# A change to a kernel

A Trainium2 kernel in raw Bass. Each change is traced through the code before it is run; then its result is given, and at the end why.

## The inputs

From the reference program:

~~~python
kernel_name = 'mk_cond_seq_d2_seqx_r4_d7c5d6'
~~~

The reference program's inputs, by name, type and shape:

~~~text
x: float32 [64, 64, 512]
itok_B_17_1546: int32 [64]
itok_B_1_2: int32 [64]
_lenS: int32 [64]
L0_cond_Wq: float32 [512, 512]
L0_cond_Wk: float32 [512, 512]
L0_cond_Wv: float32 [512, 512]
L0_cond_Wp: float32 [512, 512]
L0_cond_bp: float32 [512]
L0_cond_cW1: float32 [512, 2048]
L0_cond_cb1: float32 [2048]
L0_cond_cW2: float32 [2048, 512]
L0_cond_cb2: float32 [512]
L0_cond_mW1: float32 [1024, 2048]
L0_cond_mb1: float32 [2048]
L0_cond_mW2: float32 [2048, 512]
L0_cond_mb2: float32 [512]
L1_cond_W_down: float32 [3, 512, 256]
L1_cond_b_down: float32 [3, 256]
L1_cond_W_up: float32 [3, 256, 512]
L1_cond_b_up: float32 [3, 512]
L1_cond_gamma: float32 [3, 512]
L1_cond_beta: float32 [3, 512]
~~~

## The kernel

This version passes the check below. Parts that the changes do not touch are left out, as marked.

~~~python
from contextlib import ExitStack
import concourse.bass as bass
from concourse import mybir
P = 128
F32 = mybir.dt.float32
F32R = mybir.dt.float32r
I32 = mybir.dt.int32
ALU = mybir.AluOpType
ACT = mybir.ActivationFunctionType
AX_X = mybir.AxisListType.X
B, S, D = 64, 64, 512
H = 4 * D
R, KD = 3, 256
TOK = 512
NT = B * S // TOK
BT = TOK // S
DC = D // P
JH = H // P
NP = TOK // P
SCALE = float(D) ** -0.5
LN_EPS = 1e-5
NS = NT // 2
NQ = JH // 2
OB = (0, 2, 1, 3)
P1, P5, P7, P6, P2, P4, P3 = range(7)
# ... lines 26 to 32 left out
RING = 6
# ... lines 34 to 56 left out
    return 2 * DC * s + sum(pre[:q]) + place - (3 - pre[q])
LATE = B - 2 * BT
# ... lines 59 to 65 stand in the diff
def program(nc, xT, xk, w1c, w1m, w2c, w2m, wqT, wkT, wvT, wp, bias, target, role,
            wd, wu, bd, bu, gamma, beta, out):
# ... lines 68 to 74 left out
    with ctx:
        def sb(name, shape, dt=F32, on=ctx):
            return on.enter_context(nc.sbuf_tensor(name, shape, dt))
        def sem(name):
            return ctx.enter_context(nc.semaphore(name))
        def f32(ap):
            return ap.bitcast(F32)
        def hl(name, shape, on=ctx):
            return sb(name + "_hi", shape, F32R, on), sb(name + "_lo", shape, F32R, on)
        bias_sb = sb("bias_sb", [P, NBIAS])
        ident = sb("ident", [P, P])
        iota_p = sb("iota_p", [P, DC])
        iota_f = sb("iota_f", [P, NSLOT])
        ohb = sb("ohb", [P, DC, B])
        first_t = sb("first_t", [1, NPAIR], I32)
# ... lines 90 to 95 stand in the diff
        warm = sb("gelu_table", [P, 1])
        mx = sb("mx", [P, 1])
# ... lines 98 to 104 left out
        with ExitStack() as l1_rows:
            gam = sb("gam", [P, R, D], on=l1_rows)
            bet = sb("bet", [P, R, D], on=l1_rows)
# ... lines 108 to 113 stand in the diff
        with ExitStack() as at_pre:
# ... lines 115 to 118 left out
        with ExitStack() as sorting:
            role_i = sb("role_i", [B, 1], I32, sorting)
            role_f = sb("role_f", [B, 1], on=sorting)
            batch_f = sb("batch_f", [B, 3], on=sorting)
            group_f = sb("group_f", [B, 1], on=sorting)
            onehot = sb("onehot", [B, NG], on=sorting)
# ... lines 125 to 138 stand in the diff
            empty = sb("empty", [1, NPAIR, 2], on=sorting)
# ... lines 140 to 147 stand in the diff
            rstd = sb("rstd", [P, 2], on=l1_small)
        w2_hi, w2_lo = hl("w2", [P, 2, D])
        with ExitStack() as at_h1:
            h1_tile = sb("h1_tile", [P, DC, TOK], on=at_h1)
        h1_hi, h1_lo = hl("h1", [P, 2, TOK])
        with ExitStack() as at_h2:
            h2_tile = sb("h2_tile", [P, DC, TOK], on=at_h2)
# ... lines 155 to 160 stand in the diff
            wp_lo = sb("wp_lo", [P, DC, D], F32R, at_f2)
        f2 = sb("f2", [P, DC, TOK])
        with ExitStack() as at_wv:
            wv_hl = sb("wv_hi_lo", [P, 2, DC, D], F32R, at_wv)
        with ExitStack() as at_af:
# ... lines 166 to 172 stand in the diff
            t2 = sb("t2_hi_lo", [P, 2, DC, TOK], F32R, at_af)
            x_st = sb("x_st", [P, DC, TOK], on=at_af)
# ... lines 175 to 181 stand in the diff
            t1 = sb("t1_hi_lo", [P, 2, DC, TOK], F32R, at_cf)
            with ExitStack() as at_v:
# ... lines 184 to 192 left out
        def bank(name):
            return ctx.enter_context(nc.psum_tensor(name, [P, 512], F32))
        X = [bank(f"x{c}") for c in range(DC)]
        Y = [bank(f"y{c}") for c in range(DC)]
# ... lines 197 to 204 left out
        sort_bank, slots_bank = X[3], Y[2]
        def s_bank(m):
            return Y[m % 2]
# ... lines 208 to 213 stand in the diff
        w1_hi_s, w1_lo_s = sem("w1_hi_split"), sem("w1_lo_split")
        prod = [sem(f"product_mm_{n}") for n in ("p1", "p5", "p7", "p6", "p2", "p4", "p3")]
        p1_s, sum_s = sem("p1_copied"), sem("block_sums")
        gelu_s, hlo_s = sem("gelu_ready"), sem("h_lo_ready")
        w2_loaded = [sem("w2_loaded0"), sem("w2_loaded1")]
        w2_hi_s, w2_lo_s = sem("w2_hi_split"), sem("w2_lo_split")
        t1_mm, t2_half, t2_mm, part_s = sem("t1_sum_mm"), sem("t2_half_mm"), sem("t2_part_mm"), sem("t2_part_added")
# ... lines 221 to 237 left out
        const_in, const_s, pool_c = sem("constants_loaded"), sem("dve_constants"), sem("pool_constants")
# ... lines 239 to 242 left out
        wa_mm, wa_out, wa_stored = sem("product_mm"), sem("product_out"), [sem("qk_stored"), sem("vp_stored")]
# ... lines 244 to 253 stand in the diff
        last_a = sem("last_first_stored")
        a_stored = [sem(f"first_stored{k}") for k in range(UNROLL)]
        b_stored = [sem(f"second_stored{k}") for k in range(UNROLL)]
# ... lines 257 to 275 left out
        def _(sp):
# ... lines 277 to 284 left out
            sp.dma_start(bias_sb[:], bias).then_inc(const_in, 16)
# ... lines 286 to 291 stand in the diff
            sp.wait_ge(wa_out, 2 * DC)
# ... lines 293 to 308 left out
            def load_w2(Q):
                src = w2m if Q % (2 * NQ) >= NQ else w2c
# ... lines 311 to 354 left out
            def load_z(n, slot):
                batches_ = [batch_of(table, n) for table in (first_t, second_t)]
                if n >= 4:
                    sp.wait_ge(zl_s, n - 3)
                    sp.wait_ge(zf_s, n - 3)
                for k, b in enumerate(batches_):
                    sp.dma_start(zs[:, slot, k, :, :].rearrange("p c s -> p (c s)"),
                                 z_dram[bass.ds(b, 1)].rearrange("o p f -> (o p) f")).then_inc(zl[slot], 16)
            def store_second(n, u):
                b = batch_of(second_t, n)
                dst = out[bass.ds(b, 1)].rearrange("o s d -> (o s) d")
# ... lines 366 to 372 left out
            sp.wait_ge(z2_stored, (NS - 1) * 16)
            sp.wait_ge(prod[P3], (2 * NQ - 1) * NS)
            sp.wait_ge(pre_stored, 32 * (2 * DC * (NS - 1) + 2 * R + 1))
            load_z(0, 0)
            sp.wait_ge(brow_zero, 1)
            sp.dma_start(f32(brow[0:2]).rearrange("p r n -> p (r n)"), bd_dram).then_inc(row_in, 16)
# ... lines 379 to 381 left out
            for h, half in enumerate((wu_hi, wu_lo)):
                sp.dma_start(f32(half[:]).rearrange("p r k n -> p (r k n)"), wu_dram[h]).then_inc(wu_in, 16)
            sp.dma_start(gam[:], gamma.to_broadcast([P, R, D])).then_inc(gb_loaded, 16)
# ... lines 385 to 400 stand in the diff
                if m == 4 + 2 * DC:
                    sp.wait_ge(z2_ready, DC * NS)
                    store_z(NT - 1, h1_tile, last_stored[1])
            store_second(NPAIR - 1, NPAIR - 1)
            for u in range(UNROLL):
                sp.wait_ge(b_stored[u], 16 * ((NPAIR - 1 - u) // UNROLL + 1))
        @block.gpsimd
        def _(pool):
            nc.gpsimd.memset(ident[:], 0.0).then_inc(pool_c, 1)
            nc.gpsimd.memset(before[:], 1.0).then_inc(pool_c, 1)
            nc.gpsimd.memset(mhalf[:], -0.5).then_inc(mhalf_s, 1)
            pool.wait_ge(pool_c, 2)
            pool.wait_ge(mhalf_s, 1)
            nc.gpsimd.affine_select(out=ident[:], in_=ident[:], compare_op=ALU.not_equal, fill=1.0,
                                    base=0, pattern=[[-1, P]], channel_multiplier=1).then_inc(pool_c, 1)
            nc.gpsimd.affine_select(out=before[:], in_=before[:], compare_op=ALU.is_gt, fill=0.0,
                                    base=0, pattern=[[1, B]], channel_multiplier=-1).then_inc(pool_c, 1)
            nc.gpsimd.iota(iota_p[:], pattern=[[P, DC]], base=0, channel_multiplier=1,
                           allow_small_or_imprecise_dtypes=True).then_inc(pool_c, 1)
# ... lines 420 to 425 stand in the diff
            def pass_block(b, src, hi, lo):
                if b:
                    pool.wait_ge(pre_stored, 32 * b)
                pool.dma_start(pre_x[:], src).then_inc(pre_in, 16)
# ... lines 430 to 443 left out
            def pass_up(b):
                flat = wu.rearrange("p r k n -> p (r k n)")
                for i in range(2 * R):
                    cols = slice(i * D, (i + 1) * D)
# ... lines 448 to 452 left out
            for s in range(NS):
# ... lines 454 to 478 left out
                else:
                    pool.wait_ge(prod[P3], last)
                    nc.gpsimd.memset(f32(brow[:]), 0.0).then_inc(brow_zero, 1)
# ... lines 482 to 486 left out
            def inverse_std(n, slot):
                pool.wait_ge(ve_s, n + 1)
                nc.gpsimd.tensor_tensor(rstd[:, slot:slot + 1], veps[:, slot:slot + 1], mhalf[:],
                                        ALU.pow).then_inc(rstd_s, 1)
            def store_first(n, u):
                b = pool.value_load(first_t[0:1, bass.ds(n, 1)], min_val=0, max_val=B - 1)
# ... lines 493 to 502 stand in the diff
            for k, pair in RHS[g % 2].items():
                if i in pair:
                    return k, pair.index(i)
# ... lines 506 to 524 left out
        def _(act):
# ... lines 526 to 543 left out
            def split_a(s, i):
                if s == 0:
                    act.wait_ge(wa_out, DC if i < DC else 2 * DC)
                    src = wr[:, i, :] if i < DC else h1_tile[:, i - DC, :]
                else:
                    k = i % 6
                    act.wait_ge(wa_in[k], 16 * (2 * s - 1 + i // 6 if k < 2 else s))
                    src = wr[:, k, :]
# ... lines 552 to 555 left out
            def split_q(Q, k):
                cols = width(Q // NQ)
                if k in (0, 4, 5):
                    act.wait_ge(raw_in, raw_done(Q))
                else:
                    act.wait_ge(sums_s, 4 * (nth(Q) - 1) + {1: 2, 2: 1, 3: 3, 6: 4}[k])
                ring_hi(ring_q(Q, k), wr[:, FORM[k], cols], cols)
# ... lines 563 to 698 left out
            def output_hi(m):
# ... lines 700 to 703 left out
                t, cols = p // NP, slice(p % NP * P, (p % NP + 1) * P)
# ... lines 705 to 767 left out
            def stage_c(s):
# ... lines 769 to 771 left out
                tail(Q - 1)
                for i in range(9):
                    form(2 * s + 1, i)
# ... lines 775 to 783 stand in the diff
                tail(2 * NQ * s + 2 * NQ - 1)
            def split_z(n, u):
                if n < 2:
                    act.wait_ge(bu_loaded, 16 * R)
# ... lines 788 to 795 stand in the diff
                                               ACT.Identity, bias=bucol[:, bass.ds(r, 1), c])
                ins.then_inc(zf_s, 1)
# ... lines 798 to 804 left out
            for j in (1, 3):
                act.wait_ge(wa_mm, DC + j + 1)
                nc.scalar.copy(h1_tile[:, j, :], Y[j][:]).then_inc(wa_out, 1)
# ... lines 808 to 815 left out
            act.wait_ge(prod[P3], (2 * NQ - 1) * NS)
            act.wait_ge(wd_loaded, 16)
            for j in range(R):
# ... lines 819 to 839 stand in the diff
                          yo[0:S, (NPAIR - 1) % UNROLL, :]).then_inc(last_a, 16)
            act.wait_ge(last_a, 16)
        @block.vector
# ... lines 843 to 849 stand in the diff
            nc.vector.memset(ones2f[:], 1.0).then_inc(ones_s, 1)
# ... lines 851 to 866 left out
            def link(ins):
                did[0] += 1
                ins.then_inc(sort_v, 1)
                dve.wait_ge(sort_v, did[0])
            def sort_groups():
# ... lines 872 to 876 left out
                link(nc.vector.tensor_copy(batch_f[:, 2:3], role_f[:]))
                link(nc.vector.tensor_scalar(group_f[:], batch_f[:, 0:1], float(LATE), float(R), ALU.is_ge, ALU.mult))
                link(nc.vector.tensor_tensor(group_f[:], group_f[:], role_f[:], ALU.add))
# ... lines 880 to 913 stand in the diff
                link(nc.vector.tensor_copy(slots[:].rearrange("o v n k -> o (v n k)"), slots_bank[0:1, 64:64 + 3 * NSLOT]))
                link(nc.vector.tensor_scalar(empty[:], slots[:, 1], -1.0, 1.0, ALU.mult, ALU.add))
# ... lines 916 to 921 left out
                nc.vector.tensor_copy(role_t[:], pick[:, 1]).then_inc(sorted_s, 1)
# ... lines 923 to 932 left out
            def split_a(s, i):
                if s == 0:
                    src = wr[:, i, :] if i < DC else h1_tile[:, i - DC, :]
                else:
                    src = wr[:, i % 6, :]
# ... lines 938 to 940 left out
            def split_q(Q, k):
                cols = width(Q // NQ)
                ring_lo(ring_q(Q, k), wr[:, FORM[k], cols], cols)
# ... lines 944 to 949 left out
            def weight_sums(Q):
                cols = width(Q // NQ)
# ... lines 952 to 968 left out
            def part(Q, i):
# ... lines 970 to 973 left out
                if q:
                    dve.wait_ge(part_s, 4 * (Q - 1) + i + 1)
                    ins = nc.vector.tensor_tensor(f2[:, c, :], bank[:], f2[:, c, :], ALU.add)
                elif g % 2:
                    dve.wait_ge(x2_in, 16 * (s + 1))
                    ins = nc.vector.scalar_tensor_tensor(out=f2[:, c, :], in0=bank[:], scalar=bcol(MB2 + c),
                                                         in1=f2[:, c, :], op0=ALU.add, op1=ALU.add)
                else:
# ... lines 982 to 984 left out
                    ins = nc.vector.tensor_tensor(batches(f2[:, c, :]), batches(bank[:]), target_bias(2 * s + 1, c), ALU.add)
# ... lines 986 to 1029 left out
            def difference(s, i):
                k, h = table(1, i)
                last_part, made = 4 * (2 * NQ * s + NQ - 1), 8 * (2 * s + 1)
                if k == P5:
                    dve.wait_ge(c1_stored[h], 16 * (s + 1))
                    dve.wait_ge(part_s, last_part + 1 + 2 * h)
                if k == P7:
                    dve.wait_ge(c2_stored[h], 16 * (s + 1))
                    dve.wait_ge(part_s, last_part + 2 + 2 * h)
                if k == P6:
                    dve.wait_ge(c2_stored[h + 2], 16 * (s + 1))
                    dve.wait_ge(diff_s, made + differences(RHS[1][P5][h]))
                if k == P4:
                    dve.wait_ge(c1_stored[h + 2], 16 * (s + 1))
                    dve.wait_ge(diff_s, made + differences(RHS[1][P6][h]))
                subtract(k, h)
# ... lines 1046 to 1279 left out
            def stage_c(s):
# ... lines 1281 to 1299 left out
                difference(s, 10)
                form(s, 9)
                difference(s, 11)
# ... lines 1303 to 1324 stand in the diff
                dve.wait_ge(wa_mm, j + 1)
# ... lines 1326 to 1364 left out
            def stats(n, u):
                dve.wait_ge(u_mm, n + 1)
                nc.vector.bn_stats(st6[:], u_ps[u % 4][:]).then_inc(st_s, 1)
            def moments(n, slot):
                nc.vector.bn_aggr(mv[:, slot], st6[:]).then_inc(mv_s, 1)
                dve.wait_ge(mv_s, n + 1)
                nc.vector.tensor_scalar(veps[:, slot:slot + 1], mv[:, slot, 1:2], LN_EPS, None, ALU.add).then_inc(ve_s, 1)
            def of_role(table, r):
                return table[:, bass.ds(r, 1), :].rearrange("p o d -> p (o d)")
            def centre(n, u, r):
                if n == 0:
                    dve.wait_ge(gb_loaded, 32)
                nc.vector.scalar_tensor_tensor(out=yg[:, u % 2, :], in0=u_ps[u % 4][:], scalar=mv[:, u % 2, 0:1],
                                               in1=of_role(gam, r), op0=ALU.subtract, op1=ALU.mult).then_inc(yg_s, 1)
            def scale_shift(n, u, r, reuse):
                if reuse:
                    dve.wait_ge(b_stored[u % 4], (n - u % 4) * (16 // UNROLL))
                dve.wait_ge(yg_s, n + 1)
# ... lines 1383 to 1405 stand in the diff
                    z1_clip(s, 2 * n - 4)
                    z1_clip(s, 2 * n - 3)
                elif n < 4 + DC:
# ... lines 1409 to 1414 stand in the diff
            dve.wait_ge(st_s, NPAIR)
            moments(last, last % 2)
            centre(last, last, r)
            scale_shift(last, last, r, True)
        @block.tensor
        def _(pe):
            def mm3(ps, w, x, first, last, more=False):
                nc.tensor.matmul(ps, w[0], x[0], start=first, stop=False, skip_group_check=more)
                nc.tensor.matmul(ps, w[0], x[1], start=False, stop=False, skip_group_check=more)
                return nc.tensor.matmul(ps, w[1], x[0], start=False, stop=last, skip_group_check=more)
            def halves(tile, k, cols=slice(None)):
                return tile[:, 0, k, cols], tile[:, 1, k, cols]
            def ring(w, k):
                cols = slice(k * P, (k + 1) * P)
# ... lines 1429 to 1468 left out
            def project_v(m):
# ... lines 1470 to 1472 left out
                for k in range(DC):
                    slot = ring_a(s, DC + k) % RING
# ... lines 1475 to 1477 left out
            def scores(m):
                s, p = divmod(m, 2 * NP)
                t, x = ts[p // NP], xs[p // NP]
                cols = slice(p % NP * P, (p % NP + 1) * P)
# ... lines 1482 to 1676 left out
            def tail(Q):
# ... lines 1678 to 1692 left out
            pe.wait_ge(wd_lo_s, R)
            pe.wait_ge(ones_s, 2)
            pe.wait_ge(row_in, 16)
            def pair_role(n):
# ... lines 1697 to 1748 stand in the diff
    import concourse.bacc as bacc
# ... lines 1750 to 1785 left out
~~~

## The check

Each version is built for the chip and then run in the instruction-level simulator with its race detector on. The run must end, and the outputs must be finite and agree with the reference within bounds. A version can fail by a data race, a semaphore race, a deadlock, NaN or inf, wrong values, a read of memory that it has not written, or a refusal by the build. The simulator fills memory that was never written with NaN and refuses most reads of bytes that still belong to an earlier tile.

## Change 1, to the kernel above

~~~diff
--- before.py
+++ after.py
@@ -59,7 +59,9 @@
 NG = 2 * R
 NPAIR = B // 2 + R // 2
 NSLOT = 2 * NPAIR
-SLOTS_KNOWN = 8 + (2 * NG + 3) + NG + 11
+FOURS = B // 4 - 2
+PAIRED = (*range(2), *range(2 * FOURS, NPAIR))
+SLOTS_KNOWN = 8 + 11 + 3 * R + 20
 UNROLL = 4
 CB1, MB1, BP, CB2, MB2 = 0, JH, 2 * JH, 2 * JH + DC, 2 * JH + 2 * DC
 NBIAS = 2 * JH + 3 * DC
@@ -90,6 +92,7 @@
         second_t = sb("second_t", [1, NPAIR], I32)
         role_t = sb("role_t", [1, NPAIR], I32)
         bucol = sb("bucol", [P, R, DC])
+        bdcol = sb("bdcol", [P, R, KD // P])
         mhalf = sb("mhalf", [P, 1])
         ones2f = sb("ones2f", [P, P])
         ones2 = sb("ones2", [P, P], F32R)
@@ -108,6 +111,8 @@
             yo = sb("yo", [P, UNROLL, D], on=l1_rows)
             yg = sb("yg", [P, 2, D], on=l1_rows)
         w1_hi, w1_lo = hl("w1", [P, RING, D])
+        with ExitStack() as at_wr:
+            wf1 = sb("four_weights1", [P, 2, DC, KD], F32R, at_wr)
         wr = sb("w1_blocks", [P, 7, D])
         wd_st = wr[:, 0:6, :].rearrange("p (r h) n -> p r (h n)", h=2)
         w2_st = sb("w2_st", [P, 2, D])
@@ -125,14 +130,20 @@
             before = sb("before", [B, B], on=sorting)
             ones = sb("ones", [B, B], on=sorting)
             even = sb("even", [B, B // 2], on=sorting)
-            flags = sb("flags", [B, B // 2], on=sorting)
-            half = sb("half", [B, NG], on=sorting)
-            count = sb("count", [B, NG], on=sorting)
+            quarter = sb("quarter", [B, B // 4], on=sorting)
+            flags = sb("flags", [B, R, B // 4], on=sorting)
+            below = sb("below", [B, R], on=sorting)
+            fours = sb("fours", [B, 2, R], on=sorting)
+            twos = sb("twos", [B, R], on=sorting)
             spare = sb("spare", [B, R], on=sorting)
-            moved = sb("moved", [B, R], on=sorting)
-            shift = sb("shift", [B, R], on=sorting)
-            start = sb("start", [B, NG], on=sorting)
-            rank_r = sb("rank_r", [B, NG], on=sorting)
+            total = sb("total", [B, R], on=sorting)
+            rest_n = sb("rest_n", [B, R], on=sorting)
+            start = sb("start", [B, 3 * R], on=sorting)
+            step = sb("step", [B, R], on=sorting)
+            early = sb("early", [B, R], on=sorting)
+            back = sb("back", [B, R], on=sorting)
+            over = sb("over", [B, 2, R], on=sorting)
+            rank_r = sb("rank_r", [B, 2, R], on=sorting)
             rank = sb("rank", [B, 1], on=sorting)
             slot1 = sb("slot1", [B, NSLOT], on=sorting)
             slots = sb("slots", [1, 3, NPAIR, 2], on=sorting)
@@ -140,8 +151,6 @@
             fill = sb("fill", [1, 3, NPAIR], on=sorting)
             pick = sb("pick", [1, 3, NPAIR], on=sorting)
         with ExitStack() as l1_small:
-            hs = sb("hs", [P, 2, KD], on=l1_small)
-            ht_hi, ht_lo = hl("ht", [P, 2, KD], l1_small)
             st6 = sb("st6", [P, 6], on=l1_small)
             mv = sb("mv", [P, 2, 2], on=l1_small)
             veps = sb("veps", [P, 2], on=l1_small)
@@ -155,6 +164,8 @@
         h2_hi, h2_lo = hl("h2", [P, 2, TOK])
         pc = sb("p1_copy", [P, 2, TOK])
         with ExitStack() as at_f1:
+            wf0 = sb("four_weights0", [P, 2, DC, KD], F32R, at_f1)
+        with ExitStack() as at_f1:
             wp_hi = sb("wp_hi", [P, DC, D], F32R, at_f1)
         f1 = sb("f1", [P, DC, TOK])
         with ExitStack() as at_f2:
@@ -166,7 +177,7 @@
             zr = sb("z_rest", [P, DC, TOK], on=at_af)
             zc = sb("z_cms", [P, DC, TOK], on=at_af)
             with ExitStack() as at_l1:
-                wd_hi, wd_lo = hl("wd", [P, R, DC, KD], at_l1)
+                wd_hl = sb("wd_hi_lo", [P, R, 2, DC, KD], F32R, at_l1)
                 zs = sb("zs", [P, 4, 2, DC, S], on=at_l1)
                 zf = sb("zf", [P, 4, DC, P], on=at_l1)
             wk_hl = sb("wk_hi_lo", [P, 2, DC, D], F32R, at_af)
@@ -175,7 +186,9 @@
         a_form = sb("a_forms", [P, NF, 2, TOK], F32R)
         with ExitStack() as at_l1:
             wu_hi, wu_lo = hl("wu", [P, R, KD // P, D], at_l1)
-            z_hi, z_lo = hl("z", [P, 2, DC, P], at_l1)
+            z_hi, z_lo = hl("z", [P, 2, DC, 2 * P], at_l1)
+            hs = sb("hs", [P, 2, 2 * KD], on=at_l1)
+            ht_hi, ht_lo = hl("ht", [P, 2, 2 * KD], at_l1)
             brow = sb("brow", [P, R, KD], F32R, at_l1)
         with ExitStack() as at_cf:
             x1 = sb("x1_hi_lo", [P, 2, DC, TOK], F32R, at_cf)
@@ -208,6 +221,16 @@
         def o_bank(h):
             return X[2 + h]
         d_ps, ht_ps, u_ps = Y[0:2], Y[2:4], X
+        wf = (wf0, wf1)
+        wd_hi, wd_lo = wd_hl[:, :, 0], wd_hl[:, :, 1]
+        def hid(n):
+            return n % 2 if n < 2 else (n // 2 + 1) % 2 if n < 2 * FOURS else (n + 1) % 2
+        def alone(n):
+            return n + 1 if n < 2 else n + 1 - 2 * (FOURS - 1)
+        def four_bank(q, m):
+            return (d_ps, ht_ps)[m][hid(2 * q)][:, 0:2 * P]
+        def z_part(tile, n):
+            return tile[:, n // 2 % 2, :, n % 2 * P:(n % 2 + 1) * P]
         raw_in = sem("blocks_loaded")
         wa_in = [sem(f"product_block_loaded{k}") for k in range(6)]
         sums_s = sem("weight_sums")
@@ -244,10 +267,11 @@
         sort_in, sort_v, sort_mm, sorted_s = sem("roles_loaded"), sem("sort_vector"), sem("sort_mm"), sem("order_ready")
         wd_loaded, wd_hi_s, wd_lo_s = sem("down_loaded"), sem("down_hi"), sem("down_lo")
         wu_in = sem("up_halves_in")
-        brow_zero, row_in, bu_loaded = sem("bias_rows_zeroed"), sem("bias_rows_in"), sem("up_bias_loaded")
+        brow_zero, row_in, bu_loaded, bd_loaded = sem("bias_rows_zeroed"), sem("bias_rows_in"), sem("up_bias_loaded"), sem("down_bias_loaded")
         gb_loaded, ones_s, mhalf_s = sem("gamma_beta_loaded"), sem("ones_ready"), sem("minus_half")
         zl = [sem(f"z_loaded{k}") for k in range(4)]
-        zh_s, zl_s, zf_s = sem("z_hi_split"), sem("z_lo_split"), sem("z_plus_bias")
+        zh_s, zl_s, zf_s, zt_s = sem("z_hi_split"), sem("z_lo_split"), sem("z_plus_bias"), sem("z_turned")
+        wf_in = [sem("four_weights_in0"), sem("four_weights_in1")]
         d_mm, hgelu_s, ht_mm, ht_hi_s, ht_lo_s = sem("down_mm"), sem("down_gelu"), sem("ht_mm"), sem("ht_hi_ready"), sem("ht_lo_ready")
         u_mm, st_s, mv_s, ve_s = sem("up_mm"), sem("stats"), sem("mean_var"), sem("var_eps")
         rstd_s, yg_s, yo_s = sem("rstd"), sem("times_gamma"), sem("row_ready")
@@ -286,6 +310,7 @@
             with nc.allow_non_contiguous_dma("a table of 12 columns, once"):
                 for r in range(R):
                     sp.dma_start(bucol[:, r, :], bu[0, r].rearrange("(c p) -> p c", p=P)).then_inc(bu_loaded, 16)
+                    sp.dma_start(bdcol[:, r, :], bd[0, r].rearrange("(c p) -> p c", p=P)).then_inc(bd_loaded, 16)
             sp.dma_start(tgt_i[:], target.to_broadcast([P, B])).then_inc(const_in, 16)
             sp.wait_ge(wa_out, DC)
             sp.dma_start(wa_dram[0:DC].rearrange("j p n -> p j n"), wr[:, 0:DC, :]).then_inc(wa_stored[0], 16)
@@ -385,16 +410,29 @@
             sp.dma_start(bet[:], beta.to_broadcast([P, R, D])).then_inc(gb_loaded, 16)
             for n in range(2):
                 load_z(n + 4, n)
-            def unit(m, u, load):
-                if load:
-                    load_z(m + 6, (u + 2) % 4)
+            def load_weights(q):
+                r = sp.value_load(role_t[0:1, 2 * q:2 * q + 1], min_val=0, max_val=R - 1)
+                if q > 2:
+                    sp.wait_ge(d_mm, 2 * (q - 2) + 2)
+                sp.dma_start(f32(wf[q % 2][:]).rearrange("p h k n -> p (h k n)"),
+                             f32(wd_hl[:, bass.ds(r, 1)]).rearrange("p o h k n -> p (o h k n)")).then_inc(wf_in[q % 2], 16)
+            sp.wait_ge(wd_lo_s, R)
+            load_weights(1)
+            sp.wait_ge(hlo_s, 8 * NQ * NS)
+            load_weights(2)
+            def unit(m, u):
+                for n in (m + 6, m + 7) if m % 2 == 0 else ():
+                    if n < NPAIR:
+                        load_z(n, n % 4)
+                if m % 2 == 0 and m // 2 + 3 < FOURS:
+                    load_weights(m // 2 + 3)
                 if m:
                     store_second(m - 1, u + UNROLL - 1)
             for m in range(NPAIR):
-                if m == 4 * UNROLL + 1:
+                if m == 4 * UNROLL:
                     sp.wait_ge(last_stored[0], 16)
                     sp.wait_ge(last_stored[1], 16)
-                unit(m, m, m + 6 < NPAIR)
+                unit(m, m)
                 if m == 4:
                     sp.wait_ge(z1_ready, DC * NS)
                     store_z(NT - 2, h2_tile, last_stored[0])
@@ -420,6 +458,8 @@
             nc.gpsimd.iota(iota_f[:], pattern=[[1, NSLOT]], base=0, channel_multiplier=0,
                            allow_small_or_imprecise_dtypes=True).then_inc(pool_c, 1)
             nc.gpsimd.iota(even[:], pattern=[[2, B // 2]], base=0, channel_multiplier=0,
+                           allow_small_or_imprecise_dtypes=True).then_inc(pool_c, 1)
+            nc.gpsimd.iota(quarter[:], pattern=[[4, B // 4]], base=0, channel_multiplier=0,
                            allow_small_or_imprecise_dtypes=True).then_inc(pool_c, 1)
             def load_x_halves(t):
                 pool.dma_start(f32(xs[t % 2][:]), x_dram[t].rearrange("h p c n -> p h c n")).then_inc(x_in[t % 2], 16)
@@ -493,10 +533,16 @@
                 dst = out[bass.ds(b, 1)].rearrange("o s d -> (o s) d")
                 pool.wait_ge(yo_s, n + 1)
                 pool.dma_start(dst, yo[0:S, u % UNROLL, :]).then_inc(a_stored[u % UNROLL], 16)
-            inverse_std(0, 0)
-            for n in range(NPAIR - 1):
-                store_first(n, n)
-                inverse_std(n + 1, (n + 1) % 2)
+            for n in range(NPAIR):
+                if n in PAIRED:
+                    inverse_std(n, n % 2)
+                    if n < NPAIR - 1:
+                        store_first(n, n)
+                elif n % 2 == 0:
+                    for i in (n, n + 1):
+                        inverse_std(i, i % 2)
+                    for i in (n, n + 1):
+                        store_first(i, i)
             for u in range(UNROLL):
                 pool.wait_ge(a_stored[u], 16 * ((NPAIR - 2 - u) // UNROLL + 1))
         def table(g, i):
@@ -775,9 +821,9 @@
                 copy_p1(Q)
                 for i in range(9, 12):
                     form(2 * s + 1, i)
+                split_q(Q, P3)
                 for i in range(12, NF):
                     form(2 * s + 1, i)
-                split_q(Q, P3)
             def stage_m(s):
                 for q in range(NQ, 2 * NQ):
                     quad(2 * NQ * s + q)
@@ -788,8 +834,10 @@
                     act.wait_ge(sorted_s, 3)
                 slot = u % 4
                 act.wait_ge(zl[slot], (n - slot) * 8 + 32)
+                if n >= 4:
+                    act.wait_ge(zt_s, n - 3)
                 src = zs[:, slot].rearrange("p k c s -> p c k s")
-                nc.scalar.copy(z_hi[:, u % 2].rearrange("p c (k s) -> p c k s", k=2), src).then_inc(zh_s, 1)
+                nc.scalar.copy(z_part(z_hi, n).rearrange("p c (k s) -> p c k s", k=2), src).then_inc(zh_s, 1)
                 r = act.value_load(role_t[0:1, bass.ds(n, 1)], min_val=0, max_val=R - 1)
                 for c in range(DC):
                     ins = nc.scalar.activation(zf[:, slot, c, :].rearrange("p (k s) -> p k s", k=2), src[:, c],
@@ -819,21 +867,43 @@
                 nc.scalar.copy(wd_hi[:, j].rearrange("p k n -> p (k n)"), wd_st[:, j, :]).then_inc(wd_hi_s, 1)
             split_z(0, 0)
             split_z(1, 1)
-            def gelu_pair(n, slot):
+            def gelu_pair(n):
                 act.wait_ge(d_mm, n + 1)
-                nc.scalar.activation(hs[:, slot, :], d_ps[slot][:, 0:KD], ACT.Gelu).then_inc(hgelu_s, 1)
-            def unit(n, u, z, d):
-                act.wait_ge(ht_mm, n + 1)
-                nc.scalar.copy(ht_hi[:, u % 2, :], ht_ps[u % 2][:, 0:KD]).then_inc(ht_hi_s, 1)
-                if z:
-                    split_z(n + 2, u + 2)
-                if d:
-                    gelu_pair(n + 1, (u + 1) % 2)
-            gelu_pair(0, 0)
-            for n in range(2):
-                unit(n, n, True, True)
-            for n in range(2, NPAIR):
-                unit(n, n, n + 2 < NPAIR, n + 1 < NPAIR)
+                nc.scalar.activation(hs[:, hid(n), 0:KD], d_ps[hid(n)][:, 0:KD], ACT.Gelu).then_inc(hgelu_s, 1)
+            def split_hidden(n):
+                act.wait_ge(ht_mm, alone(n))
+                nc.scalar.copy(ht_hi[:, hid(n), 0:KD], ht_ps[hid(n)][:, 0:KD]).then_inc(ht_hi_s, 1)
+            def gelu_four(q):
+                n = 2 * q
+                if q == 1:
+                    act.wait_ge(bd_loaded, 16 * R)
+                r = act.value_load(role_t[0:1, n:n + 1], min_val=0, max_val=R - 1)
+                for m in range(KD // P):
+                    cols = slice(m * 2 * P, (m + 1) * 2 * P)
+                    act.wait_ge(d_mm, n + m + 1)
+                    bias = bdcol[:, bass.ds(r, 1), m]
+                    nc.scalar.activation(ht_hi[:, hid(n), cols], four_bank(q, m), ACT.Gelu, bias=bias)
+                    nc.scalar.activation(hs[:, hid(n), cols], four_bank(q, m), ACT.Gelu, bias=bias).then_inc(ht_hi_s, 1)
+            def gelu_next(n):
+                if n in PAIRED:
+                    gelu_pair(n)
+                else:
+                    gelu_four(n // 2)
+            gelu_pair(0)
+            for n in range(NPAIR):
+                if n in PAIRED:
+                    split_hidden(n)
+                    if n < 2:
+                        split_z(2 * n + 2, 2 * n + 2)
+                        split_z(2 * n + 3, 2 * n + 3)
+                    elif n == 2 * FOURS + 1:
+                        split_z(NPAIR - 1, NPAIR - 1)
+                    if n + 1 < NPAIR:
+                        gelu_next(n + 1)
+                elif n % 2 == 0:
+                    split_z(n + 4, n + 4)
+                    split_z(n + 5, n + 5)
+                    gelu_next(n + 2)
             b = act.value_load(first_t[0:1, NPAIR - 1:NPAIR], min_val=0, max_val=B - 1)
             act.wait_ge(yo_s, NPAIR)
             act.dma_start(out[bass.ds(b, 1)].rearrange("o s d -> (o s) d"),
@@ -843,7 +913,7 @@
         def _(dve):
             nc.vector.memset(pe_[:], 0.0).then_inc(zero_p, 1)
             nc.vector.memset(ones[:], 1.0).then_inc(const_s, 1)
-            dve.wait_ge(pool_c, 7)
+            dve.wait_ge(pool_c, 8)
             def split_projection(n, lo, hi, src):
                 dve.wait_ge(qw_hi, n + 1)
                 nc.vector.tensor_tensor(lo, src, f32(hi), ALU.subtract).then_inc(qw_lo, 1)
@@ -880,34 +950,55 @@
                 link(nc.vector.tensor_scalar(onehot[:], iota_f[0:B, 0:NG], group_f[:], None, ALU.is_equal))
             def sort_halves():
                 dve.wait_ge(sort_mm, 2)
-                link(nc.vector.tensor_scalar(count[:, 0:R], sort_bank[0:B, NG:NG + R], -1.0, None, ALU.add))
-                for r in range(NG):
-                    if r == R:
-                        link(nc.vector.scalar_tensor_tensor(out=spare[:], in0=half[:, 0:R], scalar=-2.0, in1=count[:, 0:R],
-                                                            op0=ALU.mult, op1=ALU.add))
-                        link(nc.vector.scalar_tensor_tensor(out=count[:, R:NG], in0=spare[:], scalar=1.0,
-                                                            in1=sort_bank[0:B, NG + R:2 * NG], op0=ALU.add, op1=ALU.add))
-                    link(nc.vector.tensor_scalar(flags[:], even[:], count[:, r:r + 1], None, ALU.is_lt))
-                    link(nc.vector.reduce_sum(half[:, r:r + 1], flags[:], AX_X))
+                early_n, late_n = sort_bank[0:B, NG:NG + R], sort_bank[0:B, NG + R:2 * NG]
+                def by_four(n, dst):
+                    link(nc.vector.tensor_scalar(below[:], n, -3.0, None, ALU.add))
+                    link(nc.vector.tensor_tensor(flags[:], quarter[:].unsqueeze(1).to_broadcast([B, R, B // 4]),
+                                                 below[:].unsqueeze(2).to_broadcast([B, R, B // 4]), ALU.is_lt))
+                    link(nc.vector.reduce_sum(dst, flags[:], AX_X))
+                by_four(early_n, fours[:, 0])
+                link(nc.vector.scalar_tensor_tensor(out=spare[:], in0=fours[:, 0], scalar=-4.0, in1=early_n,
+                                                    op0=ALU.mult, op1=ALU.add))
+                link(nc.vector.scalar_tensor_tensor(out=total[:], in0=spare[:], scalar=1.0, in1=late_n,
+                                                    op0=ALU.mult, op1=ALU.add))
+                by_four(total[:], fours[:, 1])
+                link(nc.vector.scalar_tensor_tensor(out=rest_n[:], in0=fours[:, 1], scalar=-4.0, in1=total[:],
+                                                    op0=ALU.mult, op1=ALU.add))
+                link(nc.vector.tensor_tensor(flags[:, :, 0:2], even[:, 0:2].unsqueeze(1).to_broadcast([B, R, 2]),
+                                             rest_n[:].unsqueeze(2).to_broadcast([B, R, 2]), ALU.is_lt))
+                link(nc.vector.reduce_sum(twos[:], flags[:, :, 0:2], AX_X))
             def sort_starts():
                 link(nc.vector.memset(start[:, 0:1], 0.0))
-                for r in range(1, NG):
-                    link(nc.vector.scalar_tensor_tensor(out=start[:, r:r + 1], in0=half[:, r - 1:r], scalar=2.0,
-                                                        in1=start[:, r - 1:r], op0=ALU.mult, op1=ALU.add))
+                sizes = [(fours[:, g, r:r + 1], 4.0) for g in range(2) for r in range(R)]
+                sizes += [(twos[:, r:r + 1], 2.0) for r in range(R - 1)]
+                for i, (n, each) in enumerate(sizes):
+                    link(nc.vector.scalar_tensor_tensor(out=start[:, i + 1:i + 2], in0=n, scalar=each,
+                                                        in1=start[:, i:i + 1], op0=ALU.mult, op1=ALU.add))
             def sort_slots():
-                link(nc.vector.tensor_tensor(rank_r[:], sort_bank[0:B, 0:NG], start[:], ALU.add))
-                link(nc.vector.scalar_tensor_tensor(out=rank_r[:, R:NG], in0=spare[:], scalar=1.0, in1=rank_r[:, R:NG],
-                                                    op0=ALU.add, op1=ALU.add))
-                link(nc.vector.scalar_tensor_tensor(out=moved[:], in0=half[:, 0:R], scalar=-2.0,
+                start_e, start_l, start_2 = [start[:, i * R:(i + 1) * R] for i in range(3)]
+                link(nc.vector.scalar_tensor_tensor(out=rank_r[:, 0], in0=fours[:, 0], scalar=-4.0,
                                                     in1=sort_bank[0:B, 0:R], op0=ALU.mult, op1=ALU.add))
-                link(nc.vector.tensor_scalar(moved[:], moved[:], 0.0, None, ALU.is_ge))
-                link(nc.vector.tensor_tensor(shift[:], start[:, R:NG], start[:, 0:R], ALU.subtract))
-                link(nc.vector.scalar_tensor_tensor(out=shift[:], in0=half[:, 0:R], scalar=-2.0, in1=shift[:],
+                link(nc.vector.scalar_tensor_tensor(out=rank_r[:, 1], in0=spare[:], scalar=1.0,
+                                                    in1=sort_bank[0:B, R:NG], op0=ALU.mult, op1=ALU.add))
+                link(nc.vector.tensor_tensor(step[:], start_2, start_l, ALU.subtract))
+                link(nc.vector.scalar_tensor_tensor(out=step[:], in0=fours[:, 1], scalar=-4.0, in1=step[:],
                                                     op0=ALU.mult, op1=ALU.add))
-                link(nc.vector.tensor_tensor(shift[:], shift[:], moved[:], ALU.mult))
-                link(nc.vector.tensor_tensor(rank_r[:, 0:R], rank_r[:, 0:R], shift[:], ALU.add))
-                link(nc.vector.tensor_tensor(rank_r[:], rank_r[:], onehot[:], ALU.mult))
-                link(nc.vector.reduce_sum(rank[:], rank_r[:], AX_X))
+                for g in range(2):
+                    link(nc.vector.scalar_tensor_tensor(out=over[:, g], in0=fours[:, 1], scalar=-4.0, in1=rank_r[:, g],
+                                                        op0=ALU.mult, op1=ALU.add))
+                link(nc.vector.tensor_scalar(over[:], over[:], 0.0, None, ALU.is_ge))
+                for g in range(2):
+                    link(nc.vector.tensor_tensor(over[:, g], over[:, g], step[:], ALU.mult))
+                    link(nc.vector.tensor_tensor(over[:, g], over[:, g], start_l, ALU.add))
+                link(nc.vector.tensor_scalar(early[:], rank_r[:, 0], 0.0, None, ALU.is_lt))
+                link(nc.vector.tensor_tensor(back[:], start_e, start_l, ALU.subtract))
+                link(nc.vector.scalar_tensor_tensor(out=back[:], in0=fours[:, 0], scalar=4.0, in1=back[:],
+                                                    op0=ALU.mult, op1=ALU.add))
+                link(nc.vector.tensor_tensor(back[:], back[:], early[:], ALU.mult))
+                link(nc.vector.tensor_tensor(rank_r[:], rank_r[:], over[:], ALU.add))
+                link(nc.vector.tensor_tensor(rank_r[:, 0], rank_r[:, 0], back[:], ALU.add))
+                link(nc.vector.tensor_tensor(rank_r[:], rank_r[:], onehot[:].rearrange("b (g r) -> b g r", g=2), ALU.mult))
+                link(nc.vector.reduce_sum(rank[:], rank_r[:].rearrange("b g r -> b (g r)"), AX_X))
                 link(nc.vector.tensor_scalar(slot1[:], iota_f[0:B, :], rank[:], None, ALU.is_equal))
             def sort_pairs():
                 dve.wait_ge(sort_mm, 3)
@@ -1303,22 +1394,21 @@
                 form(s, 10)
                 difference(s, 12)
                 form(s, 11)
+                difference(s, 13)
+                split_q(Q + 1, P3)
                 sum_p6(Q + 1)
                 sum_p7(Q + 1)
-                difference(s, 13)
                 form(s, 12)
                 form(s, 13)
-                split_q(Q + 1, P3)
             def stage_m(s):
                 for q in range(NQ, 2 * NQ):
                     quad(2 * NQ * s + q)
                 tail(2 * NQ * s + 2 * NQ - 1)
             def split_z(n, u):
                 dve.wait_ge(zh_s, n + 1)
-                pair = (slice(None), u % 2)
-                nc.vector.tensor_tensor(z_lo[pair].rearrange("p c (k s) -> p c k s", k=2),
+                nc.vector.tensor_tensor(z_part(z_lo, n).rearrange("p c (k s) -> p c k s", k=2),
                                         zs[:, u % 4].rearrange("p k c s -> p c k s"),
-                                        f32(z_hi[pair]).rearrange("p c (k s) -> p c k s", k=2),
+                                        f32(z_part(z_hi, n)).rearrange("p c (k s) -> p c k s", k=2),
                                         ALU.subtract).then_inc(zl_s, 1)
             sort_groups()
             for j in (0, 2):
@@ -1383,23 +1473,45 @@
                 dve.wait_ge(rstd_s, n + 1)
                 nc.vector.scalar_tensor_tensor(out=yo[:, u % 4, :], in0=yg[:, u % 2, :], scalar=rstd[:, u % 2:u % 2 + 1],
                                                in1=of_role(bet, r), op0=ALU.mult, op1=ALU.add).then_inc(yo_s, 1)
-            def unit(n, u, z, tail, reuse):
-                if tail:
-                    r = dve.value_load(role_t[0:1, bass.ds(n - 1, 1)], min_val=0, max_val=R - 1)
-                    stats(n - 1, u - 1)
-                    dve.wait_ge(st_s, n)
+            def role_of(n):
+                return dve.value_load(role_t[0:1, n:n + 1], min_val=0, max_val=R - 1)
+            def hidden_low(n):
                 dve.wait_ge(ht_hi_s, n + 1)
-                nc.vector.tensor_tensor(ht_lo[:, u % 2, :], ht_ps[u % 2][:, 0:KD], f32(ht_hi[:, u % 2, :]),
+                nc.vector.tensor_tensor(ht_lo[:, hid(n), 0:KD], ht_ps[hid(n)][:, 0:KD], f32(ht_hi[:, hid(n), 0:KD]),
                                         ALU.subtract).then_inc(ht_lo_s, 1)
-                if tail:
-                    moments(n - 1, (u - 1) % 2)
-                    centre(n - 1, u - 1, r)
-                if z:
-                    split_z(n + 2, u + 2)
-                if tail:
-                    scale_shift(n - 1, u - 1, r, reuse)
-            for n in range(NPAIR):
-                unit(n, n, n + 2 < NPAIR, n > 0, n > UNROLL)
+            def hidden_low_four(q):
+                n = 2 * q
+                dve.wait_ge(ht_hi_s, n + 2)
+                nc.vector.tensor_tensor(ht_lo[:, hid(n), :], hs[:, hid(n), :], f32(ht_hi[:, hid(n), :]),
+                                        ALU.subtract).then_inc(ht_lo_s, 2)
+            def rows_of_four(n, low):
+                r = role_of(n)
+                stats(n, n)
+                dve.wait_ge(st_s, n + 1)
+                moments(n, n % 2)
+                centre(n, n, r)
+                if low:
+                    split_z(n + 6, n + 6)
+                stats(n + 1, n + 1)
+                dve.wait_ge(st_s, n + 2)
+                moments(n + 1, (n + 1) % 2)
+                scale_shift(n, n, r, n + 1 > UNROLL)
+                centre(n + 1, n + 1, r)
+                if low:
+                    split_z(n + 7, n + 7)
+                scale_shift(n + 1, n + 1, r, n + 2 > UNROLL)
+            def rows_of_pair(n, low):
+                r = role_of(n)
+                stats(n, n)
+                dve.wait_ge(st_s, n + 1)
+                if n + 1 in PAIRED and n + 1 < NPAIR:
+                    hidden_low(n + 1)
+                moments(n, n % 2)
+                centre(n, n, r)
+                for i in low:
+                    split_z(i, i)
+                scale_shift(n, n, r, n + 1 > UNROLL)
+            def z_piece(n):
                 if n < 2:
                     z1_sum(s, n + 2)
                 elif n < 4:
@@ -1409,6 +1521,25 @@
                     z2_sum(s, n - 4)
                 elif n < 4 + 2 * DC:
                     z2_clip(s, n - 4 - DC)
+            hidden_low(0)
+            split_z(2, 2)
+            split_z(3, 3)
+            z_piece(0)
+            rows_of_pair(0, (4, 5))
+            z_piece(1)
+            for q in range(1, FOURS):
+                n = 2 * q
+                hidden_low_four(q)
+                if q == 1:
+                    rows_of_pair(1, (6, 7))
+                else:
+                    rows_of_four(n - 2, True)
+                z_piece(n)
+                z_piece(n + 1)
+            hidden_low(2 * FOURS)
+            rows_of_four(2 * FOURS - 2, False)
+            for n in range(2 * FOURS, NPAIR - 1):
+                rows_of_pair(n, (NPAIR - 1,) if n == 2 * FOURS else ())
             last = NPAIR - 1
             r = dve.value_load(role_t[0:1, last:last + 1], min_val=0, max_val=R - 1)
             stats(last, last)
@@ -1697,52 +1828,81 @@
                 return pe.value_load(role_t[0:1, bass.ds(n, 1)], min_val=0, max_val=R - 1)
             def rows(ap, r):
                 return ap[:, bass.ds(r, 1)].rearrange("p o n -> p (o n)")
-            def down(n, u, r):
+            def down(n, r):
                 pe.wait_ge(zl_s, n + 1)
                 if n < 2:
                     pe.wait_ge(part_s, 8 * NQ * NS - 3 + n)
-                ps = d_ps[u % 2][:, 0:KD]
+                ps = d_ps[hid(n)][:, 0:KD]
                 nc.tensor.matmul(ps, ones2[:], rows(brow[:], r), start=True, stop=False)
                 for k in range(DC):
                     w = [rows(half[:, :, k, :], r) for half in (wd_hi, wd_lo)]
-                    ins = mm3(ps, (z_hi[:, u % 2, k, :], z_lo[:, u % 2, k, :]), w, False, k == DC - 1)
+                    ins = mm3(ps, (z_part(z_hi, n)[:, k], z_part(z_lo, n)[:, k]), w, False, k == DC - 1)
                 ins.then_inc(d_mm, 1)
-            def turn(n, u):
-                pe.wait_ge(hgelu_s, n + 1)
-                if n < 2:
-                    pe.wait_ge(part_s, 8 * NQ * NS - 1 + n)
-                for k in range(KD // P):
-                    ins = nc.tensor.transpose(ht_ps[u % 2][:, k * P:(k + 1) * P], hs[:, u % 2, k * P:(k + 1) * P],
-                                              ident[:])
-                ins.then_inc(ht_mm, 1)
-                ps = u_ps[u % 4]
+            def down_four(q):
+                pe.wait_ge(zl_s, 2 * q + 2)
+                pe.wait_ge(wf_in[q % 2], 16 * ((q + 1) // 2))
+                for m in range(KD // P):
+                    for k in range(DC):
+                        w = halves(wf[q % 2], k, slice(m * P, (m + 1) * P))
+                        ins = mm3(four_bank(q, m), w, (z_hi[:, q % 2, k, :], z_lo[:, q % 2, k, :]), k == 0, k == DC - 1)
+                    ins.then_inc(d_mm, 1)
+            def turn_z(n):
+                ps = u_ps[n % 4]
                 if n < 4:
                     pe.wait_ge(z1_s, (NS - 1) * DC + n + 1)
                 else:
                     pe.wait_ge(yg_s, n - 3)
                 pe.wait_ge(zf_s, n + 1)
                 for k in range(DC):
-                    nc.tensor.matmul(ps[:, k * P:(k + 1) * P], zf[:, u % 4, k, :], ident[:], start=k == 0,
-                                     stop=False, is_transpose=True)
-            def up(n, u, r):
+                    ins = nc.tensor.matmul(ps[:, k * P:(k + 1) * P], zf[:, n % 4, k, :], ident[:], start=k == 0,
+                                           stop=False, is_transpose=True)
+                ins.then_inc(zt_s, 1)
+            def turn_hidden(n):
+                pe.wait_ge(hgelu_s, alone(n))
+                if n < 2:
+                    pe.wait_ge(part_s, 8 * NQ * NS - 1 + n)
+                for k in range(KD // P):
+                    cols = slice(k * P, (k + 1) * P)
+                    ins = nc.tensor.transpose(ht_ps[hid(n)][:, cols], hs[:, hid(n), cols], ident[:])
+                ins.then_inc(ht_mm, 1)
+            def up(n, r):
                 if n == 0:
                     pe.wait_ge(wu_in, 32)
                 pe.wait_ge(ht_lo_s, n + 1)
                 for k in range(KD // P):
                     w = [rows(half[:, :, k, :], r) for half in (wu_hi, wu_lo)]
-                    cols = slice(k * P, (k + 1) * P)
-                    ins = mm3(u_ps[u % 4][:], (ht_hi[:, u % 2, cols], ht_lo[:, u % 2, cols]), w, False,
+                    if n in PAIRED:
+                        cols = slice(k * P, (k + 1) * P)
+                    else:
+                        cols = slice((2 * k + n % 2) * P, (2 * k + n % 2 + 1) * P)
+                    ins = mm3(u_ps[n % 4][:], (ht_hi[:, hid(n), cols], ht_lo[:, hid(n), cols]), w, False,
                               k == KD // P - 1)
                 ins.then_inc(u_mm, 1)
+            def down_next(n, r):
+                if n in PAIRED:
+                    down(n, r)
+                else:
+                    down_four(n // 2)
             r = pair_role(0)
-            down(0, 0, r)
+            down(0, r)
             for n in range(NPAIR):
-                if n + 1 < NPAIR:
-                    r_next = pair_role(n + 1)
-                turn(n, n)
-                if n + 1 < NPAIR:
-                    down(n + 1, n + 1, r_next)
-                up(n, n, r)
+                if n in PAIRED:
+                    if n + 1 < NPAIR:
+                        r_next = pair_role(n + 1)
+                    turn_hidden(n)
+                    turn_z(n)
+                    if n + 1 < NPAIR:
+                        down_next(n + 1, r_next)
+                    up(n, r)
+                elif n % 2 == 0:
+                    r_next = pair_role(n + 2)
+                    turn_z(n)
+                    turn_z(n + 1)
+                    down_next(n + 2, r_next)
+                    up(n, r)
+                    up(n + 1, r)
+                else:
+                    continue
                 r = r_next
 def kernel(**inputs):
     import numpy as np
~~~

### Trace

1. The hunks, in order.
- Constants: `FOURS` = 14, `NPAIR` = 33, `PAIRED` = 0, 1, 28..32, `SLOTS_KNOWN` = 48.
- Buffers: `bdcol`; `wf1` laid over `wr`; sorting tables; `wf0` laid over `wp_hi`; `wd_hl` as one tensor; `z_hi`/`z_lo` widened to 256 columns; `hs`, `ht` moved to `at_l1`.
- Helpers `hid`, `alone`, `four_bank`, `z_part`; semaphores `bd_loaded`, `zt_s`, `wf_in`.
- SP: bias columns, `load_weights`, loads two at a time, `last_stored` wait moved from m=17 to m=16.
- Pool: `quarter` iota; `inverse_std` and `store_first` two at a time.
- ACT: P3 split moved earlier, `zt_s` wait, `gelu_four`.
- DVE: `pool_c` 8, new sort, P3 split moved, `rows_of_four`, `rows_of_pair`.
- PE: `down_four`, `turn_z` and `turn_hidden` apart, new loop.

2. Sort count. The old halves, starts and slots made 15, 6 and 11 links, so the leading 8 is `sort_groups`. New halves: 3+1+1+3+1+1+1 = 11. New starts: 1+8 = 9 = `3 * R`. New slots: 4+2+1+4+1+3+2+1+1+1 = 20. The total of 48 matches. `pool_c` now gets eight increments, and DVE waits for 8 before `quarter` is read.

3. Sort meaning. `quarter < n-3` counts floor(n/4). For an early batch of rank r, `rank_r[:, 0]` = r-4fe. If it is negative, adding start_l and `back` = start_e-start_l+4fe gives start_e+r. If it is at least 4fl, `step` gives start_2+rank-4fl. Otherwise it is start_l+rank. Late ranks add `spare`. Each stays an exact small integer. Each instruction has only one PSUM tensor input.

4. Do pairs 2..27 always form whole fours? Role remainders mod 4 sum to at most 9 and to a multiple of 4, hence at most 8, so (64-8)/4 = 14 fours exist. Rests (3,3,2) take 5 pairs, filling 28..32. One role load for n and n+1 is right.

5. Weight ring. `load_weights(3)` waits `d_mm` 4. Pairs 0 and 1 give 2, and `down_four(1)` gives 3 and 4, so `wf[1]` is free. PE waits `wf_in[q % 2]` at 16*((q+1)//2): q=1 16, q=2 16, q=3 32, q=13 112 (seventh load). These match. `wf1` covers `wr` blocks 0..3, whose `wd_st` readers end before `wd_lo_s` R. SP reads `role_t` only after `load_z(4)` waited `zl_s`, which follows ACT's `sorted_s` 3.

6. `wf0` covers `wp_hi`, and `f1` starts at the same place because that scope closes first. Does `hlo_s` 8*NQ*NS follow the last use of `f1`? The readers of `f1` are left out, so this is not decided. The same holds for the `at_cf` bytes now under wider `z`, `hs` and `ht`.

7. First trips. PE: `down(0)`, `turn_hidden(0)`, `turn_z(0)`, `down(1)`, `up(0)`; then `turn_hidden(1)`, `turn_z(1)`, `down_four(1)`, `up(1)`. DVE does `split_z(2)`, `split_z(3)`, then in `rows_of_pair(0)` splits 4 and 5. ACT provides these after `split_hidden(1)`, with `zt_s` 1 and 2 met. `down_four(1)` needs `zl_s` 4, already given. `hidden_low_four(1)` waits `ht_hi_s` 4: two from pairs 0 and 1, two from `gelu_four(1)`. Splits 6 and 7 need `zt_s` 3 and 4; `turn_z(2)` and `turn_z(3)` need `z1_sum` 2 and 3, done in `z_piece(0)` and `z_piece(1)`. No cycle.

8. Middle trip, n=10. DVE `rows_of_four(8)` splits 14 and 15. SP loads them in `unit(8)`, after storing second row 6, whose `scale_shift(6)` lies in the preceding trip. ACT waits `zt_s` 11 and 12; PE gets there through `yg_s` 7 and 8, both from `rows_of_four(6)`. `scale_shift(9)` needs row 5 stored in `unit(6)`, whose preceding `load_weights(6)` needs `d_mm` 10, from `down_four(4)`. All are behind. Pool raises `rstd_s` for 8 and 9 before storing either; DVE issues both `moments` before `scale_shift(8)`.

9. Last trips. `down(28)` brings `d_mm` to 29, as 2+26+1. `alone(28)` = 3 matches the third transpose and third paired gelu. `split_z(32)` waits `zt_s` 29, from `turn_z(28)`; its load is issued in `unit(26)`. DVE meets it in `rows_of_pair(28)`, after `hidden_low(29)`; ACT reaches it after `split_hidden(29)`. It closes.

10. Reuse. `split_z(n)` overwrites the `z_part` of n-4, and `zt_s` n-3 follows that pair's down on PE: `down(1)` precedes `turn_z(1)`. The Trainium skill's TensorE page says matmuls complete in program order. The same wait protects `zf`. `four_bank(1, 1)` is `ht_ps[0]`; its readers ended before `up(0)` passed `ht_lo_s` 1. `down_four(3)` returns to that set after `up(2)`, with `ht_lo_s` at 4. `gelu_four` reads one bank while PE fills the other.

11. Layout. `down_four` puts KD chunk m on partitions and two pairs on columns. `up` reads column block 2k+n%2, which is that pair in chunk k. The bias enters as a [P,1] column of the chunk. The new bias matches the omitted `ones2` row.

12. DRAM `z_dram`. Batches from 48 on are stored at m=4 and m=12, and SP waits on both stores at m=16. The last loads before it are pairs 20 and 21, in `unit(14)`. Are those always early? Early counts sum to 48, so remainders sum to 0, 4 or 8. With 0 or 4, at least 11 early fours cover pairs 0..21. With 8, as (3,3,2), only 10 fours cover 0..19, and pair 21 can take a late batch before the wait. The old bound was safe: 23 early pairs, wait before loading pair 23. So the margin is lost for some role draws: 3 of the 16 remainder patterns whose sum is a multiple of 4. The drawn roles are not printed. On such a draw, a DRAM race could follow if that late batch is one stored at m=12, since the Trainium skill's DMA page does not let the queue alone order a DMA that reads what an earlier DMA wrote.

13. The P3 split moved ahead of forms 12, 13 and `sum_p6`, `sum_p7`. Its ring and bank waits are left out. P3 is the last of seven products over six slots, so its slot plausibly belongs to P1, already finished; no printed line makes a cycle.

14. Weighing. No printed line fails on every schedule. The only demonstrated weakness is step 12, dependent on the data; a less visible one is the overlays of step 6. The riskiest new access otherwise is the 256-column `z_hi` reuse, closed by `act.wait_ge(zt_s, n - 3)`. The forecast is a pass, with a data race on `z_dram` or an overlay as the main alternative.

Verdict before the run: it passes the check (chance of passing: 71 in 100).

### Result

The version passed the check.

## Why change 1 passed

A near version failed with a data race:

~~~text
PsumBankConflict: PSUM bank conflict (core 0): Activation READ(y0) and the earlier PE WRITE(y0) both use PSUM bank 4, partitions 0-31, and nothing orders them: the earlier instruction is PE instruction #8609 and engine Activation is only synchronized with PE instructions through #8597.
Prior Instruction I-25861 :  PE Matmult out=[dt.float32@y0_set+256:[[512, 128], [1, 256]]] in=[dt.float32r@z_hi_set+1792:[[2048, 128], [1, 256]], dt.float32r@four_weights1_set+1920:[[2048, 128], [1, 128]]] start_tensor_calc=False stop_tensor_calc=True tile_size=(128, 128) tile_position=(0, 0)  update:S[down_mm]++1
[cut]
~~~

From that version to this one:

~~~diff
--- before.py
+++ after.py
@@ -228,4 +228,6 @@
         def alone(n):
             return n + 1 if n < 2 else n + 1 - 2 * (FOURS - 1)
+        def four_bank(q, m):
+            return (d_ps, ht_ps)[m][hid(2 * q)][:, 0:2 * P]
         def z_part(tile, n):
             return tile[:, n // 2 % 2, :, n % 2 * P:(n % 2 + 1) * P]
@@ -881,6 +883,6 @@
                     act.wait_ge(d_mm, n + m + 1)
                     bias = bdcol[:, bass.ds(r, 1), m]
-                    nc.scalar.activation(ht_hi[:, hid(n), cols], d_ps[hid(n)][:, cols], ACT.Gelu, bias=bias)
-                    nc.scalar.activation(hs[:, hid(n), cols], d_ps[hid(n)][:, cols], ACT.Gelu, bias=bias).then_inc(ht_hi_s, 1)
+                    nc.scalar.activation(ht_hi[:, hid(n), cols], four_bank(q, m), ACT.Gelu, bias=bias)
+                    nc.scalar.activation(hs[:, hid(n), cols], four_bank(q, m), ACT.Gelu, bias=bias).then_inc(ht_hi_s, 1)
             def gelu_next(n):
                 if n in PAIRED:
@@ -1841,8 +1843,7 @@
                 pe.wait_ge(wf_in[q % 2], 16 * ((q + 1) // 2))
                 for m in range(KD // P):
-                    ps = d_ps[hid(2 * q)][:, m * 2 * P:(m + 1) * 2 * P]
                     for k in range(DC):
                         w = halves(wf[q % 2], k, slice(m * P, (m + 1) * P))
-                        ins = mm3(ps, w, (z_hi[:, q % 2, k, :], z_lo[:, q % 2, k, :]), k == 0, k == DC - 1)
+                        ins = mm3(four_bank(q, m), w, (z_hi[:, q % 2, k, :], z_lo[:, q % 2, k, :]), k == 0, k == DC - 1)
                     ins.then_inc(d_mm, 1)
             def turn_z(n):
~~~

The riskiest place is where ACT reads the first hidden chunk of a four while PE produces the second. In `gelu_four`, ACT waits for PE only by `act.wait_ge(d_mm, n + m + 1)`. For m=0 that covers the first chunk's group, and PE goes straight on to the second. `(d_ps, ht_ps)[m][hid(2 * q)][:, 0:2 * P]` keeps this safe: chunk 0 is in Y[0] or Y[1], chunk 1 in Y[2] or Y[3].

The near version put both chunks in `d_ps[hid(n)]`, at columns 0 to 255 and 256 to 511. Its message shows PE writing `y0_set+256` as #8609, with ACT synchronized only through #8597. The gap of 12 is one chunk: `DC` = 4 times three matmuls. The `four_weights1` operand means q is odd, so `hid(2 * q)` is 0. The ACT instruction is not printed; it is likely one of the two m=0 activations.

The rule is in the message and in the Trainium skill's PSUM page: a TensorE write and a ScalarE read may not meet in one bank and quadrant, even at disjoint columns.

Reuse of a bank set is held by PE program order with `pe.wait_ge(ht_lo_s, n + 1)`: `down_four(3)` follows `up(2)`, which passes only once `ht_lo_s` is 4.

On a chip. No chip run of this version is shown, and a pass in the simulator leaves that open.

The trace in hindsight. The forecast was right. Step 10 decided it: "gelu_four reads one bank while PE fills the other", with reuse closed by `ht_lo_s`.



Steps 6 and 13 rest on left-out lines. For this run, the pass settles the overlay of step 6 and the ring order of step 13.

Step 12 is not settled for other role draws. The passing version still has `if m == 4 * UNROLL`. With early remainders (3,3,2) in some order, ten early fours fill pairs 0 to 19, and pair 21, loaded in `unit(14)`, can hold a late batch before that wait. If that batch is one of those stored at m=12, no printed line orders that load behind the store. Not run.

To carry over. When a matmul output is split into chunks that ACT reads one by one behind a per-chunk semaphore, check that the chunk being read and the chunk PE is writing lie in different PSUM banks, since disjoint columns of one bank still collide.
